# Group-major DRAM layout for the edge features, the running prefixes and the below-maximum blocks of the two sweeps and the pool pass

A Trainium2 kernel in raw Bass, reviewed for correctness before it was run.

## The reference

~~~python
import numpy as np
import jax
import jax.numpy as jnp
def _softmax(x, axis=-1):
    return jax.nn.softmax(x, axis=axis)
def _gelu(x):
    return jax.nn.gelu(x, approximate=True)
def _silu(x):
    return jax.nn.silu(x)
def _sigmoid(x):
    return jax.nn.sigmoid(x)
def _layernorm(x, axis=-1, eps=1e-05):
    m = jnp.mean(x, axis=axis, keepdims=True)
    v = jnp.var(x, axis=axis, keepdims=True)
    return (x - m) / jnp.sqrt(v + eps)
def _scatter_add(tgt, idx, src, axis=0):
    return tgt.at[idx].add(src)
def _segment_sum(src, seg, n):
    return jax.ops.segment_sum(src, seg, n)
kernel_name = 'mk_gnn_resnorm_d4_gnn_r32_5e09a2'
def setup_inputs(seed: int=0):
    np.random.seed(seed)
    _w = jnp.asarray
    def _rec_inputs():
        import jax
        import jax.numpy as jnp
        _gk = jax.random.key(seed)
        x = -0.0005121 + 1.001 * jax.random.normal(jax.random.fold_in(_gk, 1), (3125, 128), jnp.float32)
        src = jax.random.randint(jax.random.fold_in(_gk, 2), (50000,), 0, 3125, jnp.int32)
        dst = jax.random.randint(jax.random.fold_in(_gk, 3), (50000,), 0, 3125, jnp.int32)
        _o = jnp.argsort(dst, stable=True)
        src = src[_o]
        dst = dst[_o]
        edge_attr_128 = 0.000189758 + 1.00013 * jax.random.normal(jax.random.fold_in(_gk, 13), (50000, 128), jnp.float32)
        return (x, src, dst, edge_attr_128)
    x, src, dst, edge_attr_128 = _rec_inputs()
    def _L0_gnn_setup():
        import jax, jax.numpy as jnp
        import numpy as np
        HIDDEN = 256
        def _segment_mean(src, seg_ids, num_segments):
            s = jax.ops.segment_sum(src, seg_ids, num_segments=num_segments)
            cnt = jax.ops.segment_sum(jnp.ones((src.shape[0],), src.dtype), seg_ids, num_segments=num_segments)
            return s / jnp.maximum(cnt, 1.0)[:, None]
        key = jax.random.key(seed)
        ks = jax.random.split(key, 12)
        N, E = (25000, 12500)
        F_NODE, F_EDGE, F_OUT = (128, 128, 128)
        x = jax.random.normal(ks[0], (N, F_NODE), jnp.float32)
        edge_index = jax.random.randint(ks[1], (2, E), 0, N, jnp.int64)
        edge_attr = jax.random.normal(ks[2], (E, F_EDGE), jnp.float32)
        u = jax.random.normal(ks[3], (1, 64), jnp.float32)
        batch = jnp.zeros((N,), jnp.int64)
        s1 = 1.0 / np.sqrt(F_NODE + F_EDGE)
        s2 = 1.0 / np.sqrt(HIDDEN)
        s3 = 1.0 / np.sqrt(F_NODE + HIDDEN)
        W1a = jax.random.uniform(ks[4], (F_NODE + F_EDGE, HIDDEN), jnp.float32, -s1, s1)
        b1a = jax.random.uniform(ks[5], (HIDDEN,), jnp.float32, -s1, s1)
        W1b = jax.random.uniform(ks[6], (HIDDEN, HIDDEN), jnp.float32, -s2, s2)
        b1b = jax.random.uniform(ks[7], (HIDDEN,), jnp.float32, -s2, s2)
        W2a = jax.random.uniform(ks[8], (F_NODE + HIDDEN, HIDDEN), jnp.float32, -s3, s3)
        b2a = jax.random.uniform(ks[9], (HIDDEN,), jnp.float32, -s3, s3)
        W2b = jax.random.uniform(ks[10], (HIDDEN, F_OUT), jnp.float32, -s2, s2)
        b2b = jax.random.uniform(ks[11], (F_OUT,), jnp.float32, -s2, s2)
        return {'x': x, 'edge_index': edge_index, 'edge_attr': edge_attr, 'u': u, 'batch': batch, 'W1a': W1a, 'b1a': b1a, 'W1b': W1b, 'b1b': b1b, 'W2a': W2a, 'b2a': b2a, 'W2b': W2b, 'b2b': b2b}
    _L0_gnn_all = _L0_gnn_setup()
    _L0_gnn_in = {k: v for k, v in _L0_gnn_all.items() if k in ('u', 'W1a', 'b1a', 'W1b', 'b1b', 'W2a', 'b2a', 'W2b', 'b2b')}
    del _L0_gnn_all
    def _L1_gnn_setup():
        import jax, jax.numpy as jnp
        import numpy as np
        N = 50000
        E = 25000
        IN_C = 128
        HID = 128
        HEADS = 4
        NEG_SLOPE = 0.2
        def _gat_conv(x, src, dst, W, att_src, att_dst, bias, heads, out_c):
            n = x.shape[0]
            h = (x @ W).reshape(n, heads, out_c)
            a_src = jnp.einsum('nhc,hc->nh', h, att_src)
            a_dst = jnp.einsum('nhc,hc->nh', h, att_dst)
            e = jax.nn.leaky_relu(a_src[src] + a_dst[dst], NEG_SLOPE)
            m = jax.ops.segment_max(e, dst, num_segments=n)
            p = jnp.exp(e - m[dst])
            denom = jax.ops.segment_sum(p, dst, num_segments=n)
            alpha = p / (denom[dst] + 1e-16)
            msg = h[src] * alpha[:, :, None]
            out = jax.ops.segment_sum(msg, dst, num_segments=n)
            return out.reshape(n, heads * out_c) + bias
        key = jax.random.key(seed)
        ks = jax.random.split(key, 10)
        out_c = HID // HEADS
        glorot = lambda k, shape: jax.random.normal(k, shape, jnp.float32) * np.sqrt(2.0 / (shape[0] + shape[-1]))
        return {'x': jax.random.normal(ks[0], (N, IN_C), jnp.float32), 'edge_index': jax.random.randint(ks[1], (2, E), 0, N, jnp.int64), 'W1': glorot(ks[2], (IN_C, HEADS * out_c)), 'att_src1': glorot(ks[3], (HEADS, out_c)), 'att_dst1': glorot(ks[4], (HEADS, out_c)), 'b1': jnp.zeros((HID,), jnp.float32), 'W2': glorot(ks[5], (HID, HID)), 'att_src2': glorot(ks[6], (1, HID)), 'att_dst2': glorot(ks[7], (1, HID)), 'b2': jnp.zeros((HID,), jnp.float32)}
    _L1_gnn_all = _L1_gnn_setup()
    _L1_gnn_in = {k: v for k, v in _L1_gnn_all.items() if k in ('W1', 'att_src1', 'att_dst1', 'b1', 'W2', 'att_src2', 'att_dst2', 'b2')}
    del _L1_gnn_all
    def _L2_gnn_setup():
        import jax, jax.numpy as jnp
        import numpy as np
        N_NODES = 50000
        N_EDGES = 25000
        D_IN, D_HID, D_OUT = (128, 256, 128)
        key = jax.random.key(seed)
        ks = jax.random.split(key, 12)
        inp = {'x': jax.random.normal(ks[0], (N_NODES, D_IN), dtype=jnp.float32), 'edge_src': jax.random.randint(ks[1], (N_EDGES,), 0, N_NODES, dtype=jnp.int32), 'edge_dst': jax.random.randint(ks[2], (N_EDGES,), 0, N_NODES, dtype=jnp.int32)}
        def lin(k, fi, fo):
            return jax.random.normal(k, (fi, fo), dtype=jnp.float32) * (1.0 / np.sqrt(fi))
        inp['Ws0'] = lin(ks[3], D_IN, D_HID)
        inp['Wn0'] = lin(ks[4], D_IN, D_HID)
        inp['b0'] = jnp.zeros((D_HID,), jnp.float32)
        inp['Ws1'] = lin(ks[5], D_HID, D_HID)
        inp['Wn1'] = lin(ks[6], D_HID, D_HID)
        inp['b1'] = jnp.zeros((D_HID,), jnp.float32)
        inp['Ws2'] = lin(ks[7], D_HID, D_OUT)
        inp['Wn2'] = lin(ks[8], D_HID, D_OUT)
        inp['b2'] = jnp.zeros((D_OUT,), jnp.float32)
        return inp
    _L2_gnn_all = _L2_gnn_setup()
    _L2_gnn_in = {k: v for k, v in _L2_gnn_all.items() if k in ('Ws0', 'Wn0', 'b0', 'Ws1', 'Wn1', 'b1', 'Ws2', 'Wn2', 'b2')}
    del _L2_gnn_all
    def _L3_gnn_setup():
        import jax, jax.numpy as jnp
        import numpy as np
        N_NODES = 50000
        N_EDGES = 18750
        D = 128
        key = jax.random.key(seed)
        k1, k2, k3, k4, k5 = jax.random.split(key, 5)
        node_feats = jax.random.normal(k1, (N_NODES, D), dtype=jnp.float32)
        edge_feats = jax.random.normal(k2, (N_EDGES, D), dtype=jnp.float32)
        mlp_w = jax.random.normal(k3, (D, D), dtype=jnp.float32) * (1.0 / np.sqrt(D))
        mlp_b = jnp.zeros((D,), dtype=jnp.float32)
        scale = jnp.ones((D,), dtype=jnp.float32) * 0.1
        src = jax.random.randint(k4, (N_EDGES,), 0, N_NODES, dtype=jnp.int64)
        dst = jax.random.randint(k5, (N_EDGES,), 0, N_NODES, dtype=jnp.int64)
        return {'node_feats': node_feats, 'edge_feats': edge_feats, 'mlp_w': mlp_w, 'mlp_b': mlp_b, 'scale': scale, 'src': src, 'dst': dst}
    _L3_gnn_all = _L3_gnn_setup()
    _L3_gnn_in = {k: v for k, v in _L3_gnn_all.items() if k in ('mlp_w', 'mlp_b', 'scale')}
    del _L3_gnn_all
    return {'x': x, 'src': src, 'dst': dst, 'edge_attr_128': edge_attr_128, 'L0_gnn_u': _L0_gnn_in['u'], 'L0_gnn_W1a': _L0_gnn_in['W1a'], 'L0_gnn_b1a': _L0_gnn_in['b1a'], 'L0_gnn_W1b': _L0_gnn_in['W1b'], 'L0_gnn_b1b': _L0_gnn_in['b1b'], 'L0_gnn_W2a': _L0_gnn_in['W2a'], 'L0_gnn_b2a': _L0_gnn_in['b2a'], 'L0_gnn_W2b': _L0_gnn_in['W2b'], 'L0_gnn_b2b': _L0_gnn_in['b2b'], 'L1_gnn_W1': _L1_gnn_in['W1'], 'L1_gnn_att_src1': _L1_gnn_in['att_src1'], 'L1_gnn_att_dst1': _L1_gnn_in['att_dst1'], 'L1_gnn_b1': _L1_gnn_in['b1'], 'L1_gnn_W2': _L1_gnn_in['W2'], 'L1_gnn_att_src2': _L1_gnn_in['att_src2'], 'L1_gnn_att_dst2': _L1_gnn_in['att_dst2'], 'L1_gnn_b2': _L1_gnn_in['b2'], 'L2_gnn_Ws0': _L2_gnn_in['Ws0'], 'L2_gnn_Wn0': _L2_gnn_in['Wn0'], 'L2_gnn_b0': _L2_gnn_in['b0'], 'L2_gnn_Ws1': _L2_gnn_in['Ws1'], 'L2_gnn_Wn1': _L2_gnn_in['Wn1'], 'L2_gnn_b1': _L2_gnn_in['b1'], 'L2_gnn_Ws2': _L2_gnn_in['Ws2'], 'L2_gnn_Wn2': _L2_gnn_in['Wn2'], 'L2_gnn_b2': _L2_gnn_in['b2'], 'L3_gnn_mlp_w': _L3_gnn_in['mlp_w'], 'L3_gnn_mlp_b': _L3_gnn_in['mlp_b'], 'L3_gnn_scale': _L3_gnn_in['scale']}
def reference(x, src, dst, edge_attr_128, L0_gnn_u, L0_gnn_W1a, L0_gnn_b1a, L0_gnn_W1b, L0_gnn_b1b, L0_gnn_W2a, L0_gnn_b2a, L0_gnn_W2b, L0_gnn_b2b, L1_gnn_W1, L1_gnn_att_src1, L1_gnn_att_dst1, L1_gnn_b1, L1_gnn_W2, L1_gnn_att_src2, L1_gnn_att_dst2, L1_gnn_b2, L2_gnn_Ws0, L2_gnn_Wn0, L2_gnn_b0, L2_gnn_Ws1, L2_gnn_Wn1, L2_gnn_b1, L2_gnn_Ws2, L2_gnn_Wn2, L2_gnn_b2, L3_gnn_mlp_w, L3_gnn_mlp_b, L3_gnn_scale):
    import jax
    import jax.numpy as jnp
    def _L0_gnn_ref(x, edge_index, edge_attr, u, batch, W1a, b1a, W1b, b1b, W2a, b2a, W2b, b2b):
        import jax, jax.numpy as jnp
        import numpy as np
        HIDDEN = 256
        def _segment_mean(src, seg_ids, num_segments):
            s = jax.ops.segment_sum(src, seg_ids, num_segments=num_segments)
            cnt = jax.ops.segment_sum(jnp.ones((src.shape[0],), src.dtype), seg_ids, num_segments=num_segments)
            return s / jnp.maximum(cnt, 1.0)[:, None]
        row, col = (edge_index[0], edge_index[1])
        h = jnp.concatenate([x[row], edge_attr], axis=1)
        h = jax.nn.elu(h @ W1a + b1a) @ W1b + b1b
        agg = _segment_mean(h, col, x.shape[0])
        z = jnp.concatenate([x, agg], axis=1)
        return jax.nn.elu(z @ W2a + b2a) @ W2b + b2b
    def _L1_gnn_ref(x, edge_index, W1, att_src1, att_dst1, b1, W2, att_src2, att_dst2, b2):
        import jax, jax.numpy as jnp
        import numpy as np
        N = 50000
        E = 25000
        IN_C = 128
        HID = 128
        HEADS = 4
        NEG_SLOPE = 0.2
        def _gat_conv(x, src, dst, W, att_src, att_dst, bias, heads, out_c):
            n = x.shape[0]
            h = (x @ W).reshape(n, heads, out_c)
            a_src = jnp.einsum('nhc,hc->nh', h, att_src)
            a_dst = jnp.einsum('nhc,hc->nh', h, att_dst)
            e = jax.nn.leaky_relu(a_src[src] + a_dst[dst], NEG_SLOPE)
            m = jax.ops.segment_max(e, dst, num_segments=n)
            p = jnp.exp(e - m[dst])
            denom = jax.ops.segment_sum(p, dst, num_segments=n)
            alpha = p / (denom[dst] + 1e-16)
            msg = h[src] * alpha[:, :, None]
            out = jax.ops.segment_sum(msg, dst, num_segments=n)
            return out.reshape(n, heads * out_c) + bias
        n = x.shape[0]
        loop = jnp.arange(n, dtype=edge_index.dtype)
        src = jnp.concatenate([edge_index[0], loop])
        dst = jnp.concatenate([edge_index[1], loop])
        out_c = HID // HEADS
        h = _gat_conv(x, src, dst, W1, att_src1, att_dst1, b1, HEADS, out_c)
        h = jax.nn.elu(h)
        out = _gat_conv(h, src, dst, W2, att_src2, att_dst2, b2, 1, HID)
        return out
    def _L2_gnn_ref(x, edge_src, edge_dst, Ws0, Wn0, b0, Ws1, Wn1, b1, Ws2, Wn2, b2):
        import jax, jax.numpy as jnp
        import numpy as np
        N_NODES = 50000
        N_EDGES = 25000
        D_IN, D_HID, D_OUT = (128, 256, 128)
        n = x.shape[0]
        deg = jax.ops.segment_sum(jnp.ones(edge_dst.shape, x.dtype), edge_dst, num_segments=n)
        inv_deg = jnp.where(deg > 0, 1.0 / jnp.maximum(deg, 1.0), 0.0)[:, None]
        def sage_conv(h, Ws, Wn, b):
            agg = jax.ops.segment_sum(h[edge_src], edge_dst, num_segments=n)
            h_neigh = agg * inv_deg
            return h @ Ws + h_neigh @ Wn + b
        h = jax.nn.relu(sage_conv(x, Ws0, Wn0, b0))
        h = jax.nn.relu(sage_conv(h, Ws1, Wn1, b1))
        h = jax.nn.relu(sage_conv(h, Ws2, Wn2, b2))
        return h
    def _L3_gnn_ref(node_feats, edge_feats, mlp_w, mlp_b, scale, src, dst):
        import jax, jax.numpy as jnp
        import numpy as np
        N_NODES = 50000
        N_EDGES = 18750
        D = 128
        n = node_feats.shape[0]
        m = node_feats[src] + edge_feats
        mx = jax.ops.segment_max(m, dst, num_segments=n)
        ex = jnp.exp(m - mx[dst])
        denom = jax.ops.segment_sum(ex, dst, num_segments=n)
        a = ex / denom[dst]
        agg = jax.ops.segment_sum(m * a, dst, num_segments=n)
        h = jax.nn.relu(agg @ mlp_w.T + mlp_b)
        return h * scale + node_feats
    edge_index = jnp.stack([src, dst])
    batch0 = jnp.zeros((3125,), jnp.int32)
    x = _layernorm(x + _L0_gnn_ref(x, edge_index, edge_attr_128, L0_gnn_u, batch0, L0_gnn_W1a, L0_gnn_b1a, L0_gnn_W1b, L0_gnn_b1b, L0_gnn_W2a, L0_gnn_b2a, L0_gnn_W2b, L0_gnn_b2b), axis=-1)
    x = _layernorm(x + _L1_gnn_ref(x, edge_index, L1_gnn_W1, L1_gnn_att_src1, L1_gnn_att_dst1, L1_gnn_b1, L1_gnn_W2, L1_gnn_att_src2, L1_gnn_att_dst2, L1_gnn_b2), axis=-1)
    x = _layernorm(x + _L2_gnn_ref(x, src, dst, L2_gnn_Ws0, L2_gnn_Wn0, L2_gnn_b0, L2_gnn_Ws1, L2_gnn_Wn1, L2_gnn_b1, L2_gnn_Ws2, L2_gnn_Wn2, L2_gnn_b2), axis=-1)
    x = _layernorm(x + _L3_gnn_ref(x, edge_attr_128, L3_gnn_mlp_w, L3_gnn_mlp_b, L3_gnn_scale, src, dst), axis=-1)
    return x
_drawn_inputs = setup_inputs
def setup_inputs(seed=0):
    import zlib
    import numpy as np
    out = dict(_drawn_inputs(seed))
    spreads = {'L1_gnn_b1': (0.0, 0.1),
     'L1_gnn_b2': (0.0, 0.1),
     'L2_gnn_b0': (0.0, 0.1),
     'L2_gnn_b1': (0.0, 0.1),
     'L2_gnn_b2': (0.0, 0.1),
     'L3_gnn_mlp_b': (0.0, 0.8),
     'L3_gnn_scale': (0.10000000149011612, 0.6)}
    factors = {'L0_gnn_W1a': 3.301,
     'L0_gnn_b1a': 8.0,
     'L0_gnn_b1b': 4.486,
     'L1_gnn_att_dst1': 2.692,
     'L1_gnn_att_dst2': 4.327}
    for name, (base, spread) in spreads.items():
        noise = np.random.default_rng([zlib.crc32(name.encode()), seed]).standard_normal(out[name].shape)
        drawn = base * np.exp(spread * noise) if base else spread * noise
        out[name] = jnp.asarray(drawn.astype(out[name].dtype))
    for name, factor in factors.items():
        out[name] = (out[name] * factor).astype(out[name].dtype)
    return out
~~~

## The kernel before

This version passed the check below.

Parts that the change does not touch are left out, as marked.

~~~python
from contextlib import ExitStack
import concourse.bass as bass
from concourse import mybir
F32 = mybir.dt.float32
BF16 = mybir.dt.bfloat16
I32 = mybir.dt.int32
ALU = mybir.AluOpType
ACT = mybir.ActivationFunctionType
AX_X = mybir.AxisListType.X
P = 128
N_NODES, N_EDGES, D = 3125, 50000, 128
NB = -(-N_EDGES // P)
NT = 26
NODES = NT * P
S = NB + NT - 1
G = 4
UNROLL = 4
NG = S // G
CH = 98
NCH = 4
BCH = S // 4
COLS = 416
NCOL = NODES // COLS
PAD_NODE = NODES - 1
RING_GROUPS = {"mlp": 12, "sage0": 13, "sage1": 13, "sage2": 13}
RING_FIRST = {"mlp": 9, "sage0": 0, "sage1": 0, "sage2": 0}
NBG = -(-NB // G)
LAG = -(-(G - 1 + NT) // G)
MARKS = 8
POOL_RING, POOL_GATHER, POOL_LOADS, WIDE = 13, 6, 4, 3
NEG = -1.0e30
EPS = 1e-5
HEADS = 4
assert NG % UNROLL == 0 and UNROLL % 2 == 0 and S % (2 * G) == 0 and NCH * CH >= NB and NCOL * COLS == NODES and S <= 512 and NT * P > N_NODES + 1
assert all(n > LAG + 1 and NB + RING_FIRST[k] <= 16 * n * G for k, n in RING_GROUPS.items())
WEIGHTS = {"W1a": (2, 256), "W1bT": (2, 256), "W2a": (3, 256), "W2b": (2, 128), "gW1": (1, 128), "gW2": (1, 128),
           "gW1T": (1, 128), "gW2T": (1, 128), "att1": (1, 2), "att2": (1, 2), "b1b": (1, 2),
           "Ws0": (1, 256), "Wn0": (1, 256), "Ws1": (2, 256), "Wn1": (2, 256), "Ws2": (2, 128), "Wn2": (2, 128),
           "mlpT": (1, 128), "b2a": (1, 2), "sb0": (1, 2), "sb1": (1, 2)}
SPREAD_ROWS = {"sb2": 128, "mlp_b": 128, "b1a": 256, "b2b": 128, "gb1": 128, "gb2": 128, "scale": 128}
# ... lines 41 to 46 left out
W_AT, W_COLS = offsets({k: c * n for k, (c, n) in WEIGHTS.items()})
R_AT, R_COLS = offsets(SPREAD_ROWS)
PASSES = ["mlp", "gat1", "gat2", "sage0", "sage1", "sage2", "pool"]
ROW = {"mlp": 256, "gat1": D + HEADS, "gat2": D + 1, "sage0": 128, "sage1": 256, "sage2": 128, "pool": 128}
SUMS = {"mlp": 2 * P + 1, "gat1": D + 2 * HEADS, "gat2": D + 2, "sage0": P, "sage1": 2 * P, "sage2": P, "pool": 2 * D}
GAT = {"gat1": (0, HEADS), "gat2": (1, 1)}
BATCH = 8
NK = NG // BATCH
STEPS = BATCH * G
GAT_RING = 3 * STEPS
GAT_RING_AT = NT * (D + 2 * HEADS)
WEIGH, ADD, MARK = BATCH + 3, BATCH + 5, 5
assert NG % BATCH == 0 and HEADS * STEPS == P
STAGES = [("tab0", 13, "dve"), ("Wc", 3, "dve"), ("att", 2, "dve"), ("flag", 7, "act"), ("mT", 14, "act"),
          ("hid0", 16, "act"), ("out0", 7, "dve"), ("x1T", 7, "act"), ("h1", 9, "act"),
          ("gT", 7, "act"), ("h2", 9, "act"), ("x2T", 7, "act"), ("aT", 7, "act"), ("sh0", 16, "dve"), ("p1", 13, "act"),
          ("sh1", 16, "dve"), ("p2", 7, "act"), ("last", 14, "act dve")]
FILLS = [(name, u, who.split()[u % len(who.split())]) for name, n, who in STAGES for u in range(n)]
FIRST_FILL = {name: [f[0] for f in FILLS].index(name) for name, _, _ in STAGES}
RING = 4
TABLE_PARTS = 4
NPACK = -(-NT // 4)
TERMS = (384, 448)
def fills_read(upto, who):
    return sum(f[2] == who for f in FILLS[:upto])
def packs(per):
    return [list(range(a, min(a + per, NT))) for a in range(0, NT, per)]
SAGE = ["sage0", "sage1", "sage2"]
SQUARED = ["mlp", "gat1", "gat2", "sage0", "sage1", "sage2", "pool"]
SUMMED_ON_DVE = ["mlp", "gat1", "gat2", "sage1", "pool"]
def ring_counts():
    out, had = {}, [0] * max(RING_GROUPS.values())
    for k, n in RING_GROUPS.items():
        for j in range(NBG):
            had[j % n] += 16 * min(G, NB - j * G)
            out[k, j] = had[j % n]
    return out
RING_COUNT = ring_counts()
def program(nc, edges_i, src_blocks, ea_blocks, ea_rows, x_rows, xT_in, wpack, rpack, out):
    with ExitStack() as ctx:
        def sb(name, shape, dt=F32):
            return ctx.enter_context(nc.sbuf_tensor(name, shape, dt))
        def sem(name):
            return ctx.enter_context(nc.semaphore(name))
        table = {k: nc.dram_tensor(f"table_{k}", (NODES, ROW[k]), F32, kind="Internal").ap() for k in PASSES}
        neg_rows = nc.dram_tensor("neg_rows", (S, P), BF16, kind="Internal").ap()
        rel_rows = nc.dram_tensor("rel_rows", (S, P), BF16, kind="Internal").ap()
        end_rows = nc.dram_tensor("end_rows", (S, P), BF16, kind="Internal").ap()
        prefix_blocks = nc.dram_tensor("prefix_blocks", (NB, P, P), F32, kind="Internal").ap()
        below_blocks = nc.dram_tensor("below_blocks", (NB, P, P), F32, kind="Internal").ap()
        ps = ctx.enter_context(nc.psum_tensor("ps", [P, 8, 512], F32))
        big = sb("big", [P, 6, NODES])
        x_sb = sb("x_sb", [P, NT, D])
        xT = sb("xT", [P, NODES])
        y_and_h = sb("y_and_h", [P, NT * D + NT * (D + 2 * HEADS)])
        y_sb = y_and_h[:, 0:NT * D].rearrange("p (t f) -> p t f", t=NT)
        h_sb = y_and_h[:, NT * D:].rearrange("p (t f) -> p t f", t=NT)
        wide_sums = y_and_h[:, 0:2 * NT * D].rearrange("p (k t f) -> p k t f", k=2, t=NT)
        w_sb = sb("w_sb", [P, W_COLS])
        r_sb = sb("r_sb", [P, R_COLS])
        ident = sb("ident", [P, P])
        ones = sb("ones", [P, P])
        iota_i = sb("iota_i", [P, S], I32)
        iota = sb("iota", [P, S])
        part_i = sb("part_i", [P, 1], I32)
        part = sb("part", [P, 1])
        src_idx = sb("src_idx", [P, S], I32)
        dst_rel = sb("dst_rel", [P, S])
        ident_b = sb("ident_b", [P, P], BF16)
        border_rows = sb("border_rows", [P, 2, NCH * P], BF16)
        tile_i = sb("tile_i", [1, S], I32)
        block_i = sb("block_i", [1, S], I32)
        slot_i = {"mlp": sb("slot_mlp", [1, S], I32), "sage": sb("slot_sage", [1, S], I32)}
        neg_one = sb("neg_one", [P, 1])
        src_block = sb("src_block", [P, NB], I32)
        zeros = sb("zeros", [1, 512])
        adst = sb("adst", [P, NT, 3 * HEADS], BF16)
        Wc = sb("Wc", [P, 2, 256])
# ... lines 125 to 141 left out
        def groups_in(tile, first=0):
            words = tile.rearrange("p g f -> p (g f)") if len(tile.shape) == 3 else tile
            return [words[:, at:at + G * P].rearrange("p (g e) -> p g e", g=G) for at in range(first, words.shape[1], G * P)]
        sage_onehots = [buf for tile in (onehot, rows, ea_sb) for b in range(2) for buf in groups_in(tile[:, b])]
        sage_onehots += [buf for tile in (w_run, s_run) for b in range(2) for buf in groups_in(tile[:, b, :])]
# ... lines 147 to 154 left out
        MLP_RING = lo - RING_FIRST["mlp"] * ROW["mlp"]
# ... lines 156 to 196 left out
        def sum_rows(k):
            at = lo if k == "sage2" else 0
            return part_of_big(at, NT * SUMS[k]).rearrange("p (t f) -> p t f", t=NT)
        spare = big[:, 2, :]
        node_sums = ps[:, 0:7, :].rearrange("p a n -> p (a n)")[:, 0:NODES].rearrange("p (t f) -> p t f", t=NT)
        slot_f = {"mlp": ea_sb[0:1, 0, :, :].rearrange("p g e -> p (g e)")[:, 0:S], "sage": s_run[0:1, 0, 0:S]}
        over = {"mlp": ea_sb[0:1, 1, :, :].rearrange("p g e -> p (g e)")[:, 0:S], "sage": s_run[0:1, 1, 0:S]}
        big_rows = big[:, 3:5, :].rearrange("p a n -> p (a n)").rearrange("p (t f) -> p t f", t=NT)
        y_flat = y_sb[:, :, :].rearrange("p t f -> p (t f)")
        hidden = h_sb[:, :, :].rearrange("p t f -> p (t f)")[:, 0:8 * COLS].rearrange("p (k u n) -> p k u n", k=2, u=4)
        flags = y_sb[0:3, 0:NT // 2, :].rearrange("p t f -> p (t f)").bitcast(BF16)
        flag_columns = stat[:, 0, :]
        bc_sum = small[0:3, 0:3, :].rearrange("p a n -> p (a n)")[:, 0:256]
        def groups_at(at, n):
            return groups_in(part_of_big(at, n * G * P))
        sweep_ea = {"sage0": groups_at(3 * NODES, 2), "sage2": groups_at(4 * NODES, 2)}
        prefix = {"sage0": groups_at(3 * NODES + 1024, 2), "sage2": groups_at(4 * NODES + 1024, 2)}
        below_out = groups_at(4 * NODES + 2048, 2)
        carry = small[:, 7, 0:2]
        pool_rows = groups_in(y_flat[:, 0:POOL_GATHER * G * P])
        pool_ea = [buf for b in range(2) for buf in groups_in(rows[:, b])]
        pool_below = [buf for run in (s_run, w_run) for b in range(2) for buf in groups_in(run[:, b, :])]
        weighted_edges = part_of_big(2 * NODES, POOL_RING * G * 2 * D).rearrange("p (r f) -> p r f", f=2 * D)
        assert len(pool_ea) == len(pool_below) == POOL_LOADS and POOL_RING == RING_GROUPS["sage0"]
        assert NT * SUMS["pool"] <= 2 * NODES and POOL_RING * G * 2 * D <= 4 * NODES and CH * NCH == NBG * G
        def size_of(j):
            return min(G, NB - j * G)
        def words(buf, j):
            return buf.rearrange("p g e -> p (g e)")[:, 0:size_of(j) * P]
        def blocks_of(blocks, j):
            return blocks[j * G:j * G + size_of(j), :, :].rearrange("b p e -> p b e")
        def bank_groups(bank):
            return ps[:, bank, :].rearrange("p (g f) -> p g f", g=G)
        def neg_node(m):
            return hidden[:, 0, m, :]
        def pos_node(m):
            return hidden[:, 1, m, :]
        def weight(name, c, m0=0, m=None):
            n = WEIGHTS[name][1]
            at = W_AT[name] + c * n + m0
            return w_sb[:, at:at + (n - m0 if m is None else m)]
        def spread(name):
            return r_sb[:, R_AT[name]:R_AT[name] + SPREAD_ROWS[name]]
        def over_tiles(row):
            return row.unsqueeze(1).to_broadcast([P, NT, D])
        def pick(t):
            return slice(t * P, (t + 1) * P)
        def pack_columns(u):
            tiles = packs(4)[u]
            return slice(tiles[0] * D, (tiles[-1] + 1) * D)
        edges_loaded, weights_loaded, x_loaded = sem("edges_loaded"), sem("weights_loaded"), sem("x_loaded")
        first_weights_loaded = sem("first_weights_loaded")
        x_rows_loaded, src_ready, bias_added = sem("x_rows_loaded"), sem("src_ready"), sem("bias_added")
        iotas_ready, consts_ready = sem("iotas_ready"), sem("consts_ready")
        below_ready, keys_summed, moved_ready, tiles_spread = (
# ... lines 252 to 301 left out
        pool_gathered = [sem(f"pool_gathered{q}") for q in range(POOL_GATHER)]
        pool_ea_loaded = [sem(f"pool_ea_loaded{q}") for q in range(POOL_LOADS)]
        below_loaded = [sem(f"below_loaded{q}") for q in range(POOL_LOADS)]
        below_turned, edge_terms_ready, values_ready = sem("below_turned"), sem("edge_terms_ready"), sem("values_ready")
        exp_ready, edges_scaled = sem("exp_ready"), sem("edges_scaled")
# ... lines 307 to 342 left out
        def ring_of(k):
            at = {"mlp": MLP_RING, "sage0": 0, "sage1": 0, "sage2": 2 * NODES}[k]
            return part_of_big(at, RING_GROUPS[k] * G * ROW[k]).rearrange("p (r f) -> p r f", f=ROW[k])
        def sums_before(k):
# ... lines 347 to 355 left out
        def _(sp):
            sp.dma_start(edges_in[0:CH, :], edges_i).then_inc(edges_loaded, 16)
            sp.dma_start(xT[:, :], xT_in).then_inc(x_loaded, 16)
            def write_parts(to, rows_sb, per, ready):
                units = packs(per)
# ... lines 361 to 373 left out
            def load_ea(g, b, freed, at):
                if not early(g, 2):
                    sp.wait_ge(freed, at + g - 1)
                for j, blk in enumerate(step_values(mybir.EngineType.SP, block_i, g, NB - 1)):
                    sp.dma_start(ea_sb[:, b, j, :], ea_blocks[bass.ds(blk, 1), :, :].rearrange("o p e -> p (o e)"))\
                      .then_inc(ea_loaded[b], 16)
            def load_rows_of(rows_in_dram, to, loaded, g, b):
# ... lines 381 to 386 left out
            sp.wait_ge(sel_ready, 1)
            sp.wait_ge(slots_ready, 1)
            slots(sp, lambda g, b: load_ea(g, b, edge_product, 0), 0)
            def attention_rows(k):
                n, heads = GAT[k]
                sp.wait_ge(rows_stored, 192)
                sp.wait_ge(acc_zeroed, PASSES.index(k) + 1)
                for g in range(NG):
                    if g % BATCH == 0:
                        x = g // BATCH
                        if x >= 2:
                            sp.wait_ge(below_max_ready, n * NK + x - 1)
                        for h in range(heads):
                            for m, mask_rows in enumerate((neg_rows, end_rows)):
                                sp.dma_start(masks[h * STEPS:(h + 1) * STEPS, x % 2, m, :],
                                             mask_rows[x * STEPS:(x + 1) * STEPS, :]).then_inc(masks_loaded[x % 2], 16)
                    if g >= 2:
                        sp.wait_ge(rel_ready, n * NG + g - 1)
                    load_rows_of(rel_rows, rel_b, rel_loaded, g, g % 2)
            def store_prefixes():
                for j in range(NBG + 1):
                    if j < NBG:
                        if j >= 2:
                            sp.wait_ge(prefix_done, j)
                        sp.dma_start(sweep_ea["sage0"][j % 2][:, 0:size_of(j), :], blocks_of(ea_blocks, j))\
                          .then_inc(sweep_loaded[j % 2], 16)
                    if j:
                        sp.wait_ge(prefix_done, j + 1)
                        sp.dma_start(blocks_of(prefix_blocks, j - 1), prefix["sage0"][(j - 1) % 2][:, 0:size_of(j - 1), :])\
                          .then_inc(sweep_stored[(j - 1) % 2], 16)
            def store_below():
                for b in range(2):
                    sp.wait_ge(sweep_stored[b], 16 * (NBG // 2))
                for i in range(NBG + 1):
                    j = NBG - 1 - i
                    if i < NBG:
                        if i >= 2:
                            sp.wait_ge(below_done, i - 1)
                        sp.dma_start(prefix["sage2"][i % 2][:, 0:size_of(j), :], blocks_of(prefix_blocks, j))\
                          .then_inc(sweep_loaded[i % 2], 16)
                        sp.dma_start(sweep_ea["sage2"][i % 2][:, 0:size_of(j), :], blocks_of(ea_blocks, j))\
                          .then_inc(sweep_loaded[i % 2], 16)
                    if i:
                        sp.wait_ge(below_done, i)
                        sp.dma_start(blocks_of(below_blocks, j + 1), below_out[(i - 1) % 2][:, 0:size_of(j + 1), :])\
                          .then_inc(sweep_stored[(i - 1) % 2], 16)
            def load_edge_features():
                sp.wait_ge(summed, base["sage2"] + NG)
                for b in range(2):
                    sp.wait_ge(sweep_stored[b], 16 * NBG)
                for j in range(NBG):
                    q = j % POOL_LOADS
                    if j >= POOL_LOADS:
                        sp.wait_ge(below_turned, j - POOL_LOADS + 1)
                    sp.dma_start(pool_below[q][:, 0:size_of(j), :], blocks_of(below_blocks, j)).then_inc(below_loaded[q], 16)
                    if j >= POOL_LOADS:
                        sp.wait_ge(edges_scaled, j - POOL_LOADS + 1)
                    sp.dma_start(pool_ea[q][:, 0:size_of(j), :], blocks_of(ea_rows, j)).then_inc(pool_ea_loaded[q], 16)
            write_table("gat1", h_sb[:, :, 0:ROW["gat1"]], "h1", 3)
            attention_rows("gat1")
            write_table("gat2", h_sb[:, :, 0:ROW["gat2"]], "h2", 3)
            attention_rows("gat2")
            write_table("sage0", x_sb[:, :, :], norms=2)
            store_prefixes()
            write_table("sage1", low, "p1", 2)
            write_table("sage2", h_sb[:, :, 0:D], "p2", 4)
            store_below()
            write_table("pool", x_sb[:, :, :], norms=3)
            load_edge_features()
            full = N_NODES // P
            out_tiles = out[0:full * P, :].rearrange("(t p) f -> p t f", p=P)
            for u, tiles in enumerate(packs(4)):
                sp.wait_ge(x_ready, 3 * NPACK + u + 1)
                at = slice(tiles[0], min(tiles[-1] + 1, full))
                if at.start < at.stop:
                    sp.dma_start(out_tiles[:, at, :], x_sb[:, at, :]).then_inc(out_written, 16)
            sp.dma_start(out[full * P:N_NODES, :], x_sb[0:N_NODES - full * P, full, :]).then_inc(out_written, 16)
            sp.wait_ge(out_written, 16 * (1 + -(-full // 4)))
        @block.gpsimd
        def _(pool):
            pool.iota(iota_i[:, :], pattern=[[1, S]], base=0, channel_multiplier=0).then_inc(iotas_ready, 1)
            pool.iota(part_i[:, :], pattern=[[0, 1]], base=0, channel_multiplier=1).then_inc(iotas_ready, 1)
            pool.wait_ge(src_ready, 1)
            def gather_blocks(k, freed, at, lag):
                ring, n = ring_of(k), RING_GROUPS[k]
                pool.wait_ge(table_written, 16 * TABLE_PARTS * (PASSES.index(k) + 1))
                for j in range(NBG):
                    if j >= n:
                        pool.wait_ge(freed, at + j - n + lag)
                    for block in range(j * G, min((j + 1) * G, NB)):
                        if k == "mlp" and block == n * G - RING_FIRST[k]:
                            pool.wait_ge(slots_ready, 1)
# ... lines 479 to 494 left out
            def gather_rows_of_pool():
                pool.wait_ge(table_written, 16 * TABLE_PARTS * (PASSES.index("pool") + 1))
                for j in range(NBG):
                    q = j % POOL_GATHER
                    if j >= POOL_GATHER:
                        pool.wait_ge(edge_terms_ready, j - POOL_GATHER + 1)
                        pool.wait_ge(values_ready, j - POOL_GATHER + 1)
                    for i in range(size_of(j)):
                        block = j * G + i
                        pool.indirect_dma_start(
# ... lines 505 to 509 left out
            gather_steps("gat2")
            gather_blocks("sage0", summed, base["sage0"], LAG)
            gather_blocks("sage1", summed, base["sage1"], LAG)
            gather_blocks("sage2", summed, base["sage2"], LAG)
            gather_rows_of_pool()
        @block.tensor
        def _(pe):
# ... lines 517 to 711 left out
            def clear_sums():
                for bank in range(7):
                    n = min(512, NODES - bank * 512)
                    pe.matmul(ps[:, bank, 0:n], ones[0:1, :], zeros[0:1, 0:n], start=True, stop=False,
                              skip_group_check=True)
            def sum_pass(k):
# ... lines 718 to 721 left out
                for g in range(NG):
                    if k != "sage1":
                        tiles = step_ints(mybir.EngineType.PE, tile_i, g, NT - 1)
                    slots_of = step_ints(mybir.EngineType.PE, slot_i["sage"], g, RING_GROUPS[k] * G - 1)
                    blocks = min(g, NBG - 1)
                    pe.wait_ge(ring_filled[blocks % RING_GROUPS[k]], RING_COUNT[k, blocks])
                    pe.wait_ge(onehot_ready, all_at + g + 1)
                    def row(j):
# ... lines 730 to 739 left out
                    if k == "sage1" and own_pair_at(g):
                        own_pair(g // 12)
                    if k == "sage0":
                        if own_columns_at(g):
                            pe.wait_ge(prefix_done, g + 1)
                            column_self_term(g // 6)
                        if g < NBG:
                            spread_borders(0, g, prefix_done, g + 1 if g else 0)
                    if k == "sage2":
                        if own_rows_at(g):
                            pe.wait_ge(below_done, g)
                            row_self_term(g // 12)
                        if g < NBG:
                            spread_borders(1, NBG - 1 - g, below_done, g)
            def spread_borders(kind, j, read, times):
                if times:
                    pe.wait_ge(read, times)
                owns = sum(own_columns_at(h) for h in range(j + 1)) if kind == 0 else \
                    2 * NCOL + sum(own_rows_at(h) for h in range(NBG - j))
                if owns:
                    pe.wait_ge(self_read, owns)
                n = size_of(j) * P
                pe.matmul(ps[:, 7, 0:n], ident_b[0:CH, j:j + 1].to_broadcast([CH, P]), border_rows[0:CH, kind, 0:n],
                          start=True, stop=True).then_inc(borders_spread, 1)
            def column_self_term(u):
# ... lines 765 to 786 left out
            pe.wait_ge(read_by["act"], fills_read(FIRST_FILL["aT"], "act"))
            sum_pass("sage0")
            pe.wait_ge(sums_read, NPACK)
            turn_rows("aT", lambda t: y_sb[:, t, :], agg_scaled)
# ... lines 791 to 811 left out
            pe.wait_ge(read_by["act"], fills_read(FIRST_FILL["last"], "act"))
            sum_pass("sage2")
            pe.wait_ge(sums_read, 3 * NPACK)
            def turn_below(j):
                q = j % POOL_LOADS
                pe.wait_ge(below_loaded[q], 16 * (j // POOL_LOADS + 1))
                if j >= POOL_LOADS:
                    pe.wait_ge(exp_ready, j - POOL_LOADS + 1)
                for i in range(size_of(j)):
                    mm = pe.matmul(bank_groups(q)[:, i, :], pool_below[q][:, i, :], ident[:, :], start=True, stop=True)
                mm.then_inc(below_turned, 1)
            def sum_edges(g):
                slots_of = step_ints(mybir.EngineType.PE, slot_i["sage"], g, POOL_RING * G - 1)
                pe.wait_ge(edges_scaled, min(g, NBG - 1) + 1)
                pe.wait_ge(onehot_ready, base["pool"] + g + 1)
                if g >= 2:
# ... lines 828 to 854 left out
        def _(act):
# ... lines 856 to 861 left out
            assert W_AT["W1a"] == 0
            act.dma_start(w_sb[:, 0:first], wpack[:, 0:first]).then_inc(first_weights_loaded, 16)
            act.dma_start(r_sb[:, :], rpack.rearrange("o n -> (o n)").partition_broadcast(P)).then_inc(first_weights_loaded, 16)
            act.dma_start(src_block[:, :], src_blocks).then_inc(src_loaded, 16)
            act.wait_ge(first_weights_loaded, 32)
            act.wait_ge(x_loaded, 16)
            act.dma_start(w_sb[:, first:], wpack[:, first:]).then_inc(weights_loaded, 16)
            act.dma_start(x_sb[:, :, :], x_rows.rearrange("(t p) f -> p t f", p=P)).then_inc(x_rows_loaded, 16)
            fills = [0]
            def filled(name, u):
# ... lines 872 to 904 left out
            zeros = ones[:, 0:1].unsqueeze(2).to_broadcast([P, NT, SUMS["mlp"]])
            act.activation(mean, zeros, ACT.Copy, scale=0.0).then_inc(acc_zeroed, 1)
            def exponentials_of_hidden(g):
                act.wait_ge(pre_ready, g + 1)
# ... lines 909 to 1039 left out
        def _(dve):
# ... lines 1041 to 1109 left out
            for kind, other in enumerate((2, 3)):
                link(dve.tensor_tensor(border_f[0:CH, :].rearrange("p (c e) -> p c e", c=NCH), edges_f[0:CH, 1], edges_f[0:CH, other],
                                       ALU.not_equal))
                dve.tensor_scalar(border_rows[0:CH, kind, :], border_f[0:CH, :], NEG, None, ALU.mult).then_inc(borders_made, 1)
                dve.wait_ge(borders_made, kind + 1)
            dve.tensor_reduce(step_of_row, ident[:, :].rearrange("p (h s) -> p s h", h=HEADS), AX_X, ALU.add)
            dve.tensor_reduce(head_of_row, ident[:, :].rearrange("p (h s) -> p h s", h=HEADS), AX_X, ALU.add)
# ... lines 1117 to 1155 left out
            def add_node_terms(g):
                slots_of = step_ints(mybir.EngineType.DVE, slot_i["mlp"], g, RING_GROUPS["mlp"] * G - 1)
                blocks = min(g, NBG - 1)
                dve.wait_ge(edge_product, g + 1)
                dve.wait_ge(ring_filled[blocks % RING_GROUPS["mlp"]], RING_COUNT["mlp", blocks])
                for j in range(G):
                    ins = dve.tensor_tensor(pre(g % 2)[:, j:j + 1, :], pre(g % 2)[:, j:j + 1, :],
# ... lines 1163 to 1497 left out
            def find_prefix(j):
                b, n = j % 2, size_of(j) * P
                dve.wait_ge(borders_spread, j + 1)
                dve.wait_ge(sweep_loaded[b], 16 * (j // 2 + 1))
                if j >= 2:
                    dve.wait_ge(sweep_stored[b], 16 * (j // 2))
                dve.wait_ge(prefix_done, j + 1)
                old = prefix["sage0"][1 - b].rearrange("p g e -> p (g e)")[:, G * P - 1:G * P]
                dve.tensor_tensor_scan(words(prefix["sage0"][b], j), ps[:, 7, 0:n], words(sweep_ea["sage0"][b], j), old,
                                       ALU.add, ALU.max).then_inc(prefix_done, 1)
            dve.memset(prefix["sage0"][1][:, G - 1, P - 1:P], 0.0).then_inc(prefix_done, 1)
            for g in range(NG):
                if own_columns_at(g):
                    add_column_bias(g // 6)
                if g < NBG:
                    find_prefix(g)
            sum_pass("sage0")
            for u in range(NPACK):
                scaled_sums(u, y_sb).then_inc(agg_scaled, 1)
# ... lines 1517 to 1545 left out
            def subtract_maxima(i):
                j = NBG - 1 - i
                b, n = i % 2, size_of(j) * P
                dve.wait_ge(borders_spread, NBG + i + 1)
                dve.wait_ge(sweep_loaded[b], 16 * (NBG // 2) + 32 * (i // 2 + 1))
                if i >= 2:
                    dve.wait_ge(sweep_stored[b], 16 * (NBG // 2) + 16 * (i // 2))
                maxima = ps[:, 7, 0:n]
                dve.tensor_tensor_scan(maxima[:, ::-1], maxima[:, ::-1], words(prefix["sage2"][b], j)[:, ::-1], carry[:, b:b + 1],
                                       ALU.add, ALU.max).then_inc(maxima_done, 1)
                dve.wait_ge(maxima_done, 2 * i + 2)
                dve.tensor_copy(carry[:, 1 - b:2 - b], ps[:, 7, 0:1]).then_inc(maxima_done, 1)
                dve.tensor_tensor(words(below_out[b], j), words(sweep_ea["sage2"][b], j), maxima, ALU.subtract)\
                   .then_inc(below_done, 1)
                dve.wait_ge(maxima_done, 2 * i + 3)
            dve.memset(carry[:, :], 0.0).then_inc(maxima_done, 1)
            dve.wait_ge(maxima_done, 1)
            for g in range(NG):
                if own_rows_at(g):
                    add_row_bias(g // 12)
                if g < NBG:
                    subtract_maxima(g)
            dve.wait_ge(self_read, 2 * NCOL + NPACK)
            sum_pass("sage2")
            def join_sage(u):
                for t in packs(4)[u]:
# ... lines 1572 to 1582 left out
            def join_edges(j):
                q, n = j % POOL_LOADS, size_of(j)
                rows_of, bank = pool_rows[j % POOL_GATHER][:, 0:n, :], bank_groups(q)[:, 0:n, :]
                gathers = 16 * sum(size_of(i) for i in range(j % POOL_GATHER, j + 1, POOL_GATHER))
                dve.wait_ge(pool_gathered[j % POOL_GATHER], gathers)
                dve.wait_ge(below_turned, j + 1)
                dve.tensor_tensor(bank, bank, rows_of, ALU.add).then_inc(edge_terms_ready, 1)
                dve.wait_ge(pool_ea_loaded[q], 16 * (j // POOL_LOADS + 1))
                dve.tensor_tensor(pool_ea[q][:, 0:n, :], pool_ea[q][:, 0:n, :], rows_of, ALU.add).then_inc(values_ready, 1)
            def scale_edges(j):
                at, n = j % POOL_RING * G, size_of(j)
                dve.wait_ge(values_ready, j + 1)
                dve.wait_ge(exp_ready, j + 1)
                dve.tensor_tensor(weighted_edges[:, at:at + n, 0:D], weighted_edges[:, at:at + n, D:2 * D],
                                  pool_ea[j % POOL_LOADS][:, 0:n, :], ALU.mult).then_inc(edges_scaled, 1)
            def add_edges(g):
                tiles = step_ints(mybir.EngineType.DVE, tile_i, g, NT - 1)
                dve.wait_ge(summed, base["pool"] + g + 1)
                accumulate("pool", g, tiles, lambda j: sums_bank(g, j, 2 * D).unsqueeze(1), lambda t: acc[:, bass.ds(t, 1), :])
            for q in range(NG + 3):
                if q < NBG:
                    join_edges(q)
                if q >= 3:
                    add_edges(q - 3)
                if 1 <= q <= NBG:
                    scale_edges(q - 1)
            dve.wait_ge(accumulated, sums_before("pool") + G * NG)
# ... lines 1610 to 1621 left out
                   .then_inc(read_by["dve"], 1)
            def add_both_residuals(u):
                dve.wait_ge(read_by["dve"], fills_read(FIRST_FILL["last"] + 2 * u + 2, "dve"))
                dve.scalar_tensor_tensor(y_sb[:, of_pack(u), :], x_sb[:, of_pack(u), :], 2.0, y_sb[:, of_pack(u), :],
                                         ALU.mult, ALU.add).then_inc(y_made, 1)
            dve.wait_ge(table_written, 16 * 7 * TABLE_PARTS)
            norm(4, invert_totals, divide, pause, scale_output, add_both_residuals)
def lay_out(inputs):
    import numpy as np
    a = {k: np.asarray(v) for k, v in inputs.items()}
    n = NCH * CH * P
    src = np.zeros(n, np.int32)
    src[:N_EDGES] = a["src"]
    src_blocks = np.ascontiguousarray(src[:NB * P].reshape(NB, P).T)
    dst = np.full(n + 2, PAD_NODE, np.int32)
    dst[0] = -1
    dst[1:1 + N_EDGES] = a["dst"]
    dst[-1] = -1
    tables = [src, dst[1:-1], dst[:-2], dst[2:]]
    edges_i = np.ascontiguousarray(np.stack(tables).reshape(4, CH, NCH, P).transpose(1, 0, 2, 3)).reshape(CH, -1)
    ea = np.zeros((NB * P, D), np.float32)
    ea[:N_EDGES] = a["edge_attr_128"]
    ea_rows = ea.reshape(NB, P, D)
    ea_blocks = np.ascontiguousarray(ea_rows.transpose(0, 2, 1))
    x_rows = np.zeros((NODES, D), np.float32)
    x_rows[:N_NODES] = a["x"]
    def head_last(w, axis):
        shape = list(w.shape)
        if w.shape == (HEADS, D // HEADS):
            return w.T
        cut_shape = shape[:axis] + [HEADS, D // HEADS] + shape[axis + 1:]
        return np.swapaxes(w.reshape(cut_shape), axis, axis + 1).reshape(shape)
    gW1, gW2 = head_last(a["L1_gnn_W1"], 1), head_last(a["L1_gnn_W2"], 0)
    weights = {"W1a": a["L0_gnn_W1a"], "W1bT": a["L0_gnn_W1b"].T, "W2a": a["L0_gnn_W2a"], "W2b": a["L0_gnn_W2b"],
               "gW1": gW1, "gW2": gW2, "gW1T": gW1.T, "gW2T": gW2.T, "b1b": a["L0_gnn_b1b"].reshape(2, P).T,
               "att1": np.stack([head_last(a["L1_gnn_att_src1"], 0).reshape(P),
                                 head_last(a["L1_gnn_att_dst1"], 0).reshape(P)], axis=1),
               "att2": np.stack([a["L1_gnn_att_src2"].reshape(P), a["L1_gnn_att_dst2"].reshape(P)], axis=1),
 "Ws0": a["L2_gnn_Ws0"], "Wn0": a["L2_gnn_Wn0"],
               "Ws1": a["L2_gnn_Ws1"], "Wn1": a["L2_gnn_Wn1"], "Ws2": a["L2_gnn_Ws2"], "Wn2": a["L2_gnn_Wn2"],
               "mlpT": a["L3_gnn_mlp_w"].T, "b2a": a["L0_gnn_b2a"].reshape(2, P).T,
               "sb0": a["L2_gnn_b0"].reshape(2, P).T, "sb1": a["L2_gnn_b1"].reshape(2, P).T}
    cols = []
    for name, (c, m) in WEIGHTS.items():
        cols.append(weights[name].reshape(c, P, m).transpose(1, 0, 2).reshape(P, c * m))
    spread = {"sb2": a["L2_gnn_b2"], "mlp_b": a["L3_gnn_mlp_b"],
              "b1a": a["L0_gnn_b1a"], "b2b": a["L0_gnn_b2b"], "gb1": head_last(a["L1_gnn_b1"], 0), "gb2": a["L1_gnn_b2"], "scale": a["L3_gnn_scale"]}
    return {
        "edges_i": edges_i, "src_blocks": src_blocks, "ea_blocks": ea_blocks, "ea_rows": ea_rows, "x_rows": x_rows, "xT_in": np.ascontiguousarray(x_rows.T),
        "wpack": np.ascontiguousarray(np.concatenate(cols, axis=1)),
        "rpack": np.concatenate([spread[k].reshape(-1) for k in SPREAD_ROWS]).reshape(1, -1),
    }
def kernel(**inputs):
    import concourse.bacc as _bacc
    from concourse import mybir as _mybir
    from concourse.bass_utils import run_bass_kernel_spmd as _run
    nc = _bacc.Bacc("TRN2", target_bir_lowering=False, num_devices=1)
    arrays, args = {}, []
    for name, a in lay_out(inputs).items():
        arrays[f"in_{name}"] = a
        args.append(nc.dram_tensor(f"in_{name}", a.shape, _mybir.dt.from_np(a.dtype), kind="ExternalInput").ap())
    args.append(nc.dram_tensor("out_0", (N_NODES, D), F32, kind="ExternalOutput").ap())
    program(nc, *args)
    r = _run(nc, [arrays], core_ids=[0])
    return r.results[0]["out_0"]
~~~

## The change

The two sweeps and the pool pass move edge blocks in groups of four, and each group DMA used to gather four separate [128, 128] DRAM blocks in 512-byte runs. The change stores these tensors as `(NBG, P, G * P)`, so every partition of a group is one contiguous run of 2 KiB on both sides. The host packs `ea_swept` and `ea_rows` with `in_groups`, and the internal `prefix_blocks` and `below_blocks` take the same shape. `ea_blocks` keeps its old form for the MLP pass, which loads single blocks by a run-time index.

~~~diff
--- before.py
+++ after.py
@@ -81,9 +81,9 @@
             had[j % n] += 16 * min(G, NB - j * G)
             out[k, j] = had[j % n]
     return out
 RING_COUNT = ring_counts()
-def program(nc, edges_i, src_blocks, ea_blocks, ea_rows, x_rows, xT_in, wpack, rpack, out):
+def program(nc, edges_i, src_blocks, ea_blocks, ea_swept, ea_rows, x_rows, xT_in, wpack, rpack, out):
     with ExitStack() as ctx:
         def sb(name, shape, dt=F32):
             return ctx.enter_context(nc.sbuf_tensor(name, shape, dt))
         def sem(name):
@@ -91,10 +91,10 @@
         table = {k: nc.dram_tensor(f"table_{k}", (NODES, ROW[k]), F32, kind="Internal").ap() for k in PASSES}
         neg_rows = nc.dram_tensor("neg_rows", (S, P), BF16, kind="Internal").ap()
         rel_rows = nc.dram_tensor("rel_rows", (S, P), BF16, kind="Internal").ap()
         end_rows = nc.dram_tensor("end_rows", (S, P), BF16, kind="Internal").ap()
-        prefix_blocks = nc.dram_tensor("prefix_blocks", (NB, P, P), F32, kind="Internal").ap()
-        below_blocks = nc.dram_tensor("below_blocks", (NB, P, P), F32, kind="Internal").ap()
+        prefix_blocks = nc.dram_tensor("prefix_blocks", (NBG, P, G * P), F32, kind="Internal").ap()
+        below_blocks = nc.dram_tensor("below_blocks", (NBG, P, G * P), F32, kind="Internal").ap()
         ps = ctx.enter_context(nc.psum_tensor("ps", [P, 8, 512], F32))
         big = sb("big", [P, 6, NODES])
         x_sb = sb("x_sb", [P, NT, D])
         xT = sb("xT", [P, NODES])
@@ -222,10 +222,10 @@
         def size_of(j):
             return min(G, NB - j * G)
         def words(buf, j):
             return buf.rearrange("p g e -> p (g e)")[:, 0:size_of(j) * P]
-        def blocks_of(blocks, j):
-            return blocks[j * G:j * G + size_of(j), :, :].rearrange("b p e -> p b e")
+        def group_of(blocks, j):
+            return blocks[j, :, 0:size_of(j) * P]
         def bank_groups(bank):
             return ps[:, bank, :].rearrange("p (g f) -> p g f", g=G)
         def neg_node(m):
             return hidden[:, 0, m, :]
@@ -407,13 +407,13 @@
                 for j in range(NBG + 1):
                     if j < NBG:
                         if j >= 2:
                             sp.wait_ge(prefix_done, j)
-                        sp.dma_start(sweep_ea["sage0"][j % 2][:, 0:size_of(j), :], blocks_of(ea_blocks, j))\
+                        sp.dma_start(words(sweep_ea["sage0"][j % 2], j), group_of(ea_swept, j))\
                           .then_inc(sweep_loaded[j % 2], 16)
                     if j:
                         sp.wait_ge(prefix_done, j + 1)
-                        sp.dma_start(blocks_of(prefix_blocks, j - 1), prefix["sage0"][(j - 1) % 2][:, 0:size_of(j - 1), :])\
+                        sp.dma_start(group_of(prefix_blocks, j - 1), words(prefix["sage0"][(j - 1) % 2], j - 1))\
                           .then_inc(sweep_stored[(j - 1) % 2], 16)
             def store_below():
                 for b in range(2):
                     sp.wait_ge(sweep_stored[b], 16 * (NBG // 2))
@@ -421,15 +421,15 @@
                     j = NBG - 1 - i
                     if i < NBG:
                         if i >= 2:
                             sp.wait_ge(below_done, i - 1)
-                        sp.dma_start(prefix["sage2"][i % 2][:, 0:size_of(j), :], blocks_of(prefix_blocks, j))\
+                        sp.dma_start(words(prefix["sage2"][i % 2], j), group_of(prefix_blocks, j))\
                           .then_inc(sweep_loaded[i % 2], 16)
-                        sp.dma_start(sweep_ea["sage2"][i % 2][:, 0:size_of(j), :], blocks_of(ea_blocks, j))\
+                        sp.dma_start(words(sweep_ea["sage2"][i % 2], j), group_of(ea_swept, j))\
                           .then_inc(sweep_loaded[i % 2], 16)
                     if i:
                         sp.wait_ge(below_done, i)
-                        sp.dma_start(blocks_of(below_blocks, j + 1), below_out[(i - 1) % 2][:, 0:size_of(j + 1), :])\
+                        sp.dma_start(group_of(below_blocks, j + 1), words(below_out[(i - 1) % 2], j + 1))\
                           .then_inc(sweep_stored[(i - 1) % 2], 16)
             def load_edge_features():
                 sp.wait_ge(summed, base["sage2"] + NG)
                 for b in range(2):
@@ -437,12 +437,12 @@
                 for j in range(NBG):
                     q = j % POOL_LOADS
                     if j >= POOL_LOADS:
                         sp.wait_ge(below_turned, j - POOL_LOADS + 1)
-                    sp.dma_start(pool_below[q][:, 0:size_of(j), :], blocks_of(below_blocks, j)).then_inc(below_loaded[q], 16)
+                    sp.dma_start(words(pool_below[q], j), group_of(below_blocks, j)).then_inc(below_loaded[q], 16)
                     if j >= POOL_LOADS:
                         sp.wait_ge(edges_scaled, j - POOL_LOADS + 1)
-                    sp.dma_start(pool_ea[q][:, 0:size_of(j), :], blocks_of(ea_rows, j)).then_inc(pool_ea_loaded[q], 16)
+                    sp.dma_start(words(pool_ea[q], j), group_of(ea_rows, j)).then_inc(pool_ea_loaded[q], 16)
             write_table("gat1", h_sb[:, :, 0:ROW["gat1"]], "h1", 3)
             attention_rows("gat1")
             write_table("gat2", h_sb[:, :, 0:ROW["gat2"]], "h2", 3)
             attention_rows("gat2")
@@ -1642,8 +1642,12 @@
     ea = np.zeros((NB * P, D), np.float32)
     ea[:N_EDGES] = a["edge_attr_128"]
     ea_rows = ea.reshape(NB, P, D)
     ea_blocks = np.ascontiguousarray(ea_rows.transpose(0, 2, 1))
+    def in_groups(blocks):
+        padded = np.zeros((NBG * G, P, P), np.float32)
+        padded[:NB] = blocks
+        return np.ascontiguousarray(padded.reshape(NBG, G, P, P).transpose(0, 2, 1, 3)).reshape(NBG, P, G * P)
     x_rows = np.zeros((NODES, D), np.float32)
     x_rows[:N_NODES] = a["x"]
     def head_last(w, axis):
         shape = list(w.shape)
@@ -1666,9 +1670,9 @@
         cols.append(weights[name].reshape(c, P, m).transpose(1, 0, 2).reshape(P, c * m))
     spread = {"sb2": a["L2_gnn_b2"], "mlp_b": a["L3_gnn_mlp_b"],
               "b1a": a["L0_gnn_b1a"], "b2b": a["L0_gnn_b2b"], "gb1": head_last(a["L1_gnn_b1"], 0), "gb2": a["L1_gnn_b2"], "scale": a["L3_gnn_scale"]}
     return {
-        "edges_i": edges_i, "src_blocks": src_blocks, "ea_blocks": ea_blocks, "ea_rows": ea_rows, "x_rows": x_rows, "xT_in": np.ascontiguousarray(x_rows.T),
+        "edges_i": edges_i, "src_blocks": src_blocks, "ea_blocks": ea_blocks, "ea_swept": in_groups(ea_blocks), "ea_rows": in_groups(ea_rows), "x_rows": x_rows, "xT_in": np.ascontiguousarray(x_rows.T),
         "wpack": np.ascontiguousarray(np.concatenate(cols, axis=1)),
         "rpack": np.concatenate([spread[k].reshape(-1) for k in SPREAD_ROWS]).reshape(1, -1),
     }
 def kernel(**inputs):
~~~

## The check

The check is the build for the chip, then a run in the instruction-level simulator with its race detector on. The run must end, and the outputs must be finite and agree with the reference within bounds. The ways it can end:

A. it passes
B. a data race: two accesses to the same memory (SBUF, PSUM or DRAM) that nothing orders, a PSUM bank conflict among them
C. a semaphore race: a wait that different increments can meet, or an increment or clear that is not ordered with a wait and can change what the wait sees
D. deadlock or hang: instructions wait on each other for ever, whether the build finds the cycle, the simulator stops, or the run times out
E. NaN or inf turns up in an output or on the way
F. wrong values: finite, but they differ from the reference by more than the check allows
G. a read of memory that was never written or still holds another tile's data, or an access out of bounds
H. the build refuses the kernel: no space, an operand or instruction that the hardware rules do not allow, or a check of the builder such as low-precision accumulation
I. the chip stops the program with an error

## The review, before the run

Constants: NB = 391, G = 4, NBG = 98, so groups 0 to 96 hold four blocks and group 97 holds three. NB padded to NBG * G is 392, which `in_groups` allocates.

**Layout.** The old source was `blocks[j*G : j*G+size].rearrange("b p e -> p b e")`, so partition p, word g*128+e held `blocks[4j+g, p, e]`. `in_groups` does `reshape(NBG, G, P, P).transpose(0, 2, 1, 3)` and then `reshape(NBG, P, G * P)`, so `[j, p, g*128+e]` is the same element. This holds for `ea_blocks` (partition is feature) and for `ea_rows` (partition is edge), since D = P. `prefix_blocks` and `below_blocks` are written and read through the same `group_of`, so they only need to agree with themselves.

**Short group.** `group_of(blocks, 97)` and `words(buf, 97)` both take 384 columns. The last 128 columns of group 97 in the internal tensors are never written, and no load reads them. In `store_below` the last trip has j = -1 and uses only `j + 1` = 0, so no negative index reaches `group_of`.

**SBUF operands.** `words` merges "p g e" into "p (g e)". Every buffer passed to it comes from `groups_in`, which cut it from a flat run of G * P words, so the merge is legal. The DVE already used `words` on `sweep_ea`, `prefix` and `below_out`. `pool_ea` and `pool_below` are new callers, with the same construction.

**DMA form.** Both sides are now [128, 512] (or [128, 384]) float32. A full group is one contiguous DRAM range of 65,536 elements. If that is flattened, its count just passes 16 bits, but `sp.dma_start(xT[:, :], xT_in)` is a larger contiguous load that already passes. There are fewer and longer descriptors than before, well below the descriptor limit in the Trainium skill's "DMA: Bandwidth & Descriptors". Dtypes match.

**Arguments.** The `lay_out` order is edges_i, src_blocks, ea_blocks, ea_swept, ea_rows, x_rows, xT_in, wpack, rpack. The new signature has that order, and `out` is appended last.

**Prefix sweep.** Each DMA still increments once by 16.
- The load of j waits `prefix_done` >= j. The memset gives 1, so j means `find_prefix(j-2)` has finished with that buffer.
- The store of j-1 waits `prefix_done` >= j+1, which is `find_prefix(j-1)` finished.
- The DVE waits `sweep_stored[b]` >= 16*(j//2) before overwriting.
- Each parity ends at 16*49 loads and 16*49 stores.

**Below sweep.**
- `store_below` waits 16*49 on both stored semaphores before reading `prefix_blocks`.
- Two loads per trip give 32, matched by `16 * (NBG // 2) + 32 * (i // 2 + 1)`.
- The next load of a buffer waits `below_done` >= i-1, which is trip i-2 finished.
- The store of trip i-1 waits `below_done` >= i.

**Pool.** `load_edge_features` waits `16 * NBG` on each stored semaphore, which is 49+49 stores per parity, so all of `below_blocks` has landed. Reuse of `pool_below` is held by `below_turned`, and reuse of `pool_ea` by `edges_scaled`. No wait changed, and each DMA covers the same SBUF bytes as before.

**PSUM and numerics.** Neither is touched; the same float32 values reach the same places.

**Least trust.** The unshown lines deserve the least: a remaining use of `blocks_of`, a use of `ea_rows` in its old (NB, P, D) shape, or a local called `words` in the SP function. Every visible use of the three was converted consistently, and the MLP load uses `ea_blocks`, whose shape is kept. A second-order concern is faster DMAs exposing a latent race, but the orderings above do not rely on timing.

Chances: A 94%, B 1.5%, C 0.5%, D 0.5%, E 0.5%, F 1%, G 0.5%, H 1.4%, I 0.1%.

Forecast: A.

## The result

The version passed the check. It also gave the right result on a Trainium2 chip.

## Why

The change moves the same float32 values between the same SBUF bytes. It alters only where they lie in DRAM and how each DMA names them. Four places carry most of the risk.

**Element mapping.** The old source was `blocks[j * G:j * G + size_of(j), :, :].rearrange("b p e -> p b e")`, so word g\*128+e of partition p was `blocks[4j+g, p, e]`. The host now does `padded.reshape(NBG, G, P, P).transpose(0, 2, 1, 3)` and reshapes to `(NBG, P, G * P)`, which puts that element at `[j, p, g*128+e]`. Leaving out the transpose would keep every shape legal and exchange rows between partitions, giving finite wrong values. The MLP pass still indexes single blocks with `ea_blocks[bass.ds(blk, 1), :, :]`. That is why `ea_blocks` keeps its shape and the sweeps get the separate `ea_swept`.

**The short group.** NB is 391 and NBG is 98, so group 97 has three blocks. `padded` has 392 blocks, because 391 blocks could not be reshaped to `(98, 4, …)`. On the device both `group_of` and `words` cut at `size_of(j) * P`, 384 columns for group 97. The internal `prefix_blocks` and `below_blocks` now have 128 columns in group 97 that nothing writes. The loads skip them by the same cut. A load of all 512 columns would have read DRAM that was never written.

**Order through DRAM.** `prefix_blocks` is written in one sweep and read in the next. `store_below` first waits `sweep_stored[b]` for `16 * (NBG // 2)`, which is 784. Each parity has 49 stores of 16, so the wait can be met only when all of them have landed. `load_edge_features` waits `16 * NBG`, or 1568, which is 49 prefix stores plus 49 below stores per parity. This holds only while each group remains one DMA with one increment of 16, and the rewrite keeps that. A group split into several DMAs would have let these waits pass early.

**Reuse of SBUF buffers.**
- In the prefix sweep the load of group j, from j = 2 on, waits `prefix_done` at j. The `dve.memset` gives one increment and groups 0 to j-2 give j-1, so the last reader of that buffer has finished.
- The store of group j-1 waits j+1, which includes its own scan.
- On the DVE, `dve.wait_ge(sweep_stored[b], 16 * (j // 2))` keeps the scan from overwriting a prefix buffer still being stored.
- In the below sweep two loads share `sweep_loaded[b]`, and the DVE waits for the sum of both, 32 per use. The next pair on that semaphore is issued only after `sp.wait_ge(below_done, i - 1)`, that is, after trip i-2 has consumed the previous pair. Later increments therefore cannot stand in for missing ones.
- In the pool pass `below_turned` holds back the refill of `pool_below`, and `edges_scaled` holds back that of `pool_ea`.

No line of this synchronisation was changed. The earlier version passed with it, and the race detector accepted it again with the new transfers.

The argument lists also had to agree, since `program(nc, *args)` is positional. `lay_out` returns `ea_swept` between `ea_blocks` and `ea_rows`, as the new signature expects. `ea_swept` and `ea_rows` have the same shape, so exchanging those two would have built and given wrong values.

The evidence does not show whether the longer runs save time, nor which single line the pass depends on. None of the slips named here was run.

## On a chip

A simulator pass leaves open how the 16 DMA engines really overlap and finish, which the Trainium skill's "DMA: Bandwidth & Descriptors" describes as unordered except through the full completion count. This version also gave the right result on a Trainium2 chip, and in the code every shown wait for a DMA on these buffers to complete is for a full multiple of 16. How often it was run there, and how fast it was, is not shown.

## The review in hindsight

The forecast was right. The step that decided it was "Layout", which reduced the old and the new access to the same element, `blocks[4j+g, p, e]`. With the remark "No wait changed, and each DMA covers the same SBUF bytes as before", it left the existing synchronisation valid. The counts of 49 stores per parity against 16\*49 and `16 * NBG` then closed the order through DRAM.

The short group was treated as a case of its own, 384 columns on both sides, including the last trip of `store_below` where j is -1. That closed the reading of the unwritten 128 columns.

One point was left thinner than it could be. The review matched the 32 per trip on `sweep_loaded` and gave the `below_done` wait, but did not join the two into the reason why two DMAs may share that semaphore. The reason is that the wait takes their sum and that `below_done` holds back the next pair. The conclusion stands.

## What to carry to other kernels

When a DRAM layout is repacked, write the old and the new address of one general element side by side, for the host packing and for each device access, and do the short last group separately. An internal tensor rounded up to whole groups can have parts that nothing writes, so check that every load is cut exactly like its store. Check that each transfer is still one DMA with one increment, because the existing waits count them. When one semaphore serves several DMAs, check that the wait takes their full sum and that no later DMA can add to it before then.
